# A change to a kernel

A Trainium2 kernel in raw Bass. Each change is traced through the code before it is run; then its result is given, and at the end why.

## The inputs

From the reference program:

~~~python
kernel_name = 'mk_gnn_preln_d2_gnn_r32_069f83'
~~~

The reference program's inputs, by name, type and shape:

~~~text
x: float32 [3125, 256]
src: int32 [50000]
dst: int32 [50000]
edge_type_16: int32 [50000]
edge_weight1: float32 [50000, 1]
L0_gnn_W_pool: float32 [256, 256]
L0_gnn_b_pool: float32 [256]
L0_gnn_W_self: float32 [256, 256]
L0_gnn_b_self: float32 [256]
L0_gnn_W_neigh: float32 [256, 256]
L0_gnn_b_neigh: float32 [256]
L1_gnn_task_embedding: float32 [256]
L1_gnn_edge_emb: float32 [16, 256]
L1_gnn_msg_W: float32 [256, 256]
L1_gnn_msg_b: float32 [256]
L1_gnn_att_W1: float32 [1024, 256]
L1_gnn_att_b1: float32 [256]
L1_gnn_att_W2: float32 [256, 1]
L1_gnn_att_b2: float32 [1]
L1_gnn_edge_scale: float32 []
L1_gnn_ma_W1: float32 [256, 512]
L1_gnn_ma_b1: float32 [512]
L1_gnn_ma_W2: float32 [512, 512]
L1_gnn_ma_b2: float32 [512]
L1_gnn_up_W1: float32 [512, 256]
L1_gnn_up_b1: float32 [256]
L1_gnn_up_W2: float32 [256, 256]
L1_gnn_up_b2: float32 [256]
L1_gnn_ua_W1: float32 [256, 512]
L1_gnn_ua_b1: float32 [512]
L1_gnn_ua_W2: float32 [512, 512]
L1_gnn_ua_b2: float32 [512]
L1_gnn_ln_g: float32 [256]
L1_gnn_ln_b: float32 [256]
~~~

## The kernel

This version passes the check below. Parts that the changes do not touch are left out, as marked.

~~~python
import concourse.bass as bass
from concourse import mybir
from contextlib import ExitStack
from itertools import count
def gnn_two_layers(nc, A, out):
    fp32, bf16, i32 = mybir.dt.float32, mybir.dt.bfloat16, mybir.dt.int32
    ALU, ACT, AX = mybir.AluOpType, mybir.ActivationFunctionType, mybir.AxisListType
    P = 128
    N, D = A["x"].shape
    E = A["src"].shape[0]
    TY = A["L1_gnn_edge_emb"].shape[0]
    WIN = P - TY
    NT = -(-N // WIN)
    LAST = N - (NT - 1) * WIN
    GN = 4
    NG = NT // GN
    assert NG * GN == NT and D == 2 * P
    ROW = 512
# ... lines 19 to 22 left out
    AW = D + TY
    SG = 4
# ... lines 25 to 30 left out
    NEG = 3.0e38
    GW = SG * P
    CH = -(-E // P)
    CL = E - (P - 1) * CH
    BJ = 8
    NBJ = -(-CH // BJ)
# ... lines 37 to 41 left out
    hist_d = nc.dram_tensor("hist_d", [P * CH + 1 + P, D], fp32, kind="Internal").ap()
# ... lines 43 to 61 left out
    with top:
# ... lines 63 to 66 left out
        acc = sbt("acc", [P, NT * AW], fp32)
# ... lines 68 to 74 left out
        up = sbt("up", [P, NT * D], fp32)
# ... lines 76 to 86 left out
        def bank(b, n=1):
            return ps[:, b * 512:(b + n) * 512]
# ... lines 89 to 108 left out
        with b1:
# ... lines 110 to 174 left out
            def _(eng):
# ... lines 176 to 190 left out
                for i in range(NG):
                    for n, (k0, k1) in enumerate(halves_of(i)):
                        eng.wait_ge(hpo_ready, i + n + 1)
                        rows = slice((i * GN + k0) * WIN, (i * GN + k1) * WIN)
# ... lines 195 to 200 left out
            def _(eng):
# ... lines 202 to 208 left out
                def root(i):
                    eng.wait_ge(var_ready, i + 1)
                    eng.activation(sd[:, i * GN:(i + 1) * GN], ve[:, i * GN:(i + 1) * GN], ACT.Sqrt).then_inc(sd_ready, 1)
                root(0)
                for i in range(NG + 2):
                    if i + 1 < NG:
                        root(i + 1)
                    if i < NG:
                        eng.wait_ge(nb_ready, i + 1)
                        for t in tiles(i):
                            ins = eng.activation(up[0:WIN, t * D:(t + 1) * D], x[:, t * D:(t + 1) * D], ACT.Relu,
# ... lines 220 to 243 left out
            def _(eng):
# ... lines 245 to 253 left out
                for i in range(NG + 1):
                    if i < NG:
                        eng.wait_ge(h_ready, i + 1)
                        to = bank(2 * (i % 2), 2)
                        for k in range(GN):
                            for hf in range(2):
                                at = (i * GN + k) * D + hf * P
                                ins = eng.transpose(to[:, k * 256 + hf * WIN:k * 256 + (hf + 1) * WIN],
                                                    up[0:WIN, at:at + P], ident[0:WIN, 0:WIN])
# ... lines 263 to 278 left out
            def _(eng):
# ... lines 280 to 291 left out
                eng.tensor_scalar(wrap[:, :], pcol[:, :], float(WIN), float(-WIN), ALU.is_ge, ALU.mult).then_inc(io_read, 1)
# ... lines 293 to 305 left out
                def scales(i):
                    g = slice(i * GN, (i + 1) * GN)
# ... lines 308 to 310 left out
                    eng.scalar_tensor_tensor(out=nb[:, g], in0=mv3[:, g, 0], scalar=-1.0, in1=rs[:, g],
                                             op0=ALU.mult, op1=ALU.mult).then_inc(nb_ready, 1)
# ... lines 313 to 331 left out
            return 0 <= g < NGR
        def wait(eng, sem, n):
            if n > 0:
                eng.wait_ge(sem, n)
        def over_groups(step, ring, lag):
            for g in range(NGR + lag):
                step(g, g % ring, g // ring)
        load_no = count()
        def windows(eng, g):
            n = next(load_no)
            regs = [eng.alloc_register(name=f"win{n}_{k}") for k in range(SG)]
            eng.load(regs, wins[0:1, g * SG:(g + 1) * SG])
# ... lines 344 to 350 stand in the diff
            SMALL.append(SMALL[-1] + cols_of)
        assert SMALL[-1] <= NT * AW and SMALL[0] <= 13 * ROW
# ... lines 353 to 363 stand in the diff
            def s(name, shape, dt):
                return sbt(name, shape, dt, b2)
            def s2(name, shape, dt, n=2):
                return [sbt(f"{name}{r}", shape, dt, b2) for r in range(n)]
            second_sems = []
            def sem2(name):
                second_sems.append(nc.alloc_semaphore(name))
                return second_sems[-1]
            RINGG = 6
            RINGH = 2
            own = s("own", [P, CH], fp32)
            low = s("low", [P, CH], fp32)
# ... lines 376 to 383 left out
            first_state = s("first_state", [P, D], fp32)
            zrow = s("zrow", [1, D], fp32)
            node_hot = s2("node_hot", [P, BJ * WIN], bf16, 6)
            win_hot = s2("win_hot", [P, BJ * NT], bf16, 6)
            cnt_n = s("cnt_n", [WIN, NT], fp32)
            end_f = s("end_f", [WIN, NT], fp32)
            end_z = s("end_z", [WIN, NT], fp32)
            end_t = s("end_t", [WIN, NT], fp32)
            end_0 = s("end_0", [WIN, NT], fp32)
            zeros_n = s("zeros_n", [WIN, NT], fp32)
            tied_b = s("tied_b", [P, WIN], fp32)
            tied_w = s("tied_w", [P, NT], fp32)
# ... lines 396 to 402 stand in the diff
            nat_ii = acc[0:ER, 0:3 * ROW].bitcast(i32)
            nat_f = acc[0:ER, 5 * ROW:6 * ROW]
            fld = acc[0:ER, 8 * ROW:(8 + FLD) * ROW]
            junk = acc[:, 13 * ROW:14 * ROW]
            cnt = s("cnt", [ER, NT + 1], fp32)
            j_i = s("j_i", [NGR, SG], i32)
            jf = s("jf", [NGR, SG], fp32)
            s_f = s("s_f", [NGR, NT + 1], fp32)
            nsl = s("nsl", [NGR, NT], fp32)
            nsl_i = s("nsl_i", [NGR, NT], i32)
            zero = s("zero", [NGR, NT], fp32)
            cum = s("cum", [NGR, NT], fp32)
# ... lines 415 to 421 left out
            maw1, maw2, uaw1, uaw2 = (acc[:, a * D:b * D] for a, b in ((0, 4), (4, 12), (12, 16), (16, 24)))
            vw, taskB, c1B, embT = (up[:, a:b] for a, b in ((0, 512), (736, 768), (768, 800), (800, 832)))
            ab1, emb, rsb, rres = (up[0:TY, a:a + D] for a in (1024, 1280, 1536, 1792))
            rres2 = up[0:TY, 2048:2304]
            msgw, msgwT = (up[:, a * D:b * D] for a, b in ((24, 26), (26, 28)))
            ngot = [sem2(f"ngot{r}") for r in range(4)]
# ... lines 428 to 438 left out
            tied_ready = sem2("tied_ready")
# ... lines 440 to 500 left out
            J_LAST = B0 + NBJ * BS
            J_END = J_LAST + LATE
            J_END1 = J_END + LATE + 2
            def at(j, first, stride, n):
                return (j - first) // stride if j >= first and (j - first) % stride == 0 and (j - first) // stride < n else None
# ... lines 506 to 526 left out
            def _(eng):
# ... lines 528 to 534 left out
                for f, name in ((1, "dst"), (0, "src"), (2, "edge_type_16")):
                    to = nat_ii[:, f * ROW:(f + 1) * ROW]
                    eng.dma_start(to[0:main, :], A[name][0:main * ROW].rearrange("(p e) -> p e", e=ROW)).then_inc(edges_in, 16)
                    for r in range(main, ER):
                        n = min(ROW, E - r * ROW)
                        eng.dma_start(to[r:r + 1, 0:n], A[name][r * ROW:r * ROW + n].rearrange("(p e) -> p e", p=1)).then_inc(edges_in, 16)
                eng.wait_ge(link_set, 1)
                eng.dma_start(link_d.rearrange("(p o) -> p o", o=1), edge[:, 6:7]).then_inc(link_out, 16)
                eng.dma_start(hist_d[P * CH:P * CH + 1, :], zrow[:, :]).then_inc(link_out, 16)
# ... lines 544 to 547 left out
                for q in range(NHJ):
                    for j0, j1 in stores(q):
                        eng.wait_ge(stepped, j1)
                        eng.dma_start(hist_d[0:P * CH, :].rearrange("(p j) f -> p (j f)", p=P)[:, j0 * D:j1 * D],
# ... lines 552 to 584 left out
            def _(eng):
# ... lines 586 to 588 left out
                for q in range(NGJ):
                    if q >= RINGG:
                        eng.wait_ge(gw_ready, (q - RINGG + 1) * GJ)
                    for j in range(q * GJ, min(CH, (q + 1) * GJ)):
                        eng.indirect_dma_start(row_at(j), None, hp_d[:, :],
                                               bass.IndirectOffsetOnAxis(ap=chain_src[:, j:j + 1], axis=0)).then_inc(got[q % RINGG], 16)
                    if q == 0:
                        eng.iota(j_i[:, :], [[1, SG]], base=0, channel_multiplier=SG).then_inc(io_set2, 1)
                        eng.iota(run_i[:, :], [[0, 1]], base=1, channel_multiplier=1).then_inc(io_set2, 1)
                for r in range(RINGH):
                    eng.wait_ge(saved[r], 16 * sum(len(stores(q)) for q in range(r, NHJ, RINGH)))
                eng.wait_ge(link_out, 32)
# ... lines 601 to 607 stand in the diff
            def _(eng):
                def first_layer(n, b1s):
                    eng.wait_ge(vec_ready, n + 1)
                    for f in range(4):
                        ins = eng.activation(v1[:, n * 4 + f:n * 4 + f + 1], bank(4 + n)[:, f:f + 1], ACT.Gelu, bias=b1s[:, f:f + 1])
                    ins.then_inc(vec_taken, 1)
                def second_layer(n, b2s):
                    eng.wait_ge(vec_ready, 3 + n)
                    for f in range(4):
                        ins = eng.activation(v2[:, n * 4 + f:n * 4 + f + 1], bank(6 + n)[:, f:f + 1], ACT.Identity, bias=b2s[:, f:f + 1])
                    ins.then_inc(vec_taken, 1)
                    eng.wait_ge(vec_taken, 3 + n)
# ... lines 620 to 624 left out
                for j in range(CH):
# ... lines 626 to 631 left out
                    i = at(j, X_PUT, XS, NG)
# ... lines 633 to 645 left out
                eng.activation(carry, bank(5)[:, 0:D], ACT.Copy).then_inc(carried, 1)
            @block.tensor
            def _(eng):
# ... lines 649 to 655 left out
                def turn_h(i):
                    if i >= 1:
                        eng.wait_ge(hT_ready, i)
                    for k in range(GN):
                        for hf in range(2):
                            c = (i * GN + k) * D + hf * P
                            ins = eng.transpose(bank(4, 2)[:, k * 256 + hf * WIN:k * 256 + (hf + 1) * WIN],
                                                up[0:WIN, c:c + P], ident[0:WIN, 0:WIN])
                    ins.then_inc(t_ready, 1)
# ... lines 665 to 742 left out
                for j in range(CH):
                    i = at(j, X0, XS, NG)
                    if i is not None:
                        turn_h(i)
                    i = at(j, X_MM, XS, NG)
# ... lines 748 to 765 left out
                    q = at(j, B0, BS, NBJ)
# ... lines 767 to 786 left out
            def _(eng):
                step = count(1)
                def after(ins):
                    ins.then_inc(prep, 1)
                    eng.wait_ge(prep, next(step))
# ... lines 792 to 797 left out
                eng.memset(smask[:, 0:1], -NEG)
# ... lines 799 to 801 left out
                after(eng.tensor_scalar(smask[:, 1:CH], off[:, 0:CH - 1], -NEG, None, ALU.mult))
                eng.tensor_tensor(edge[:, 2:3], own[:, 0:1], edge[:, 0:1], ALU.is_equal)
                eng.tensor_tensor(edge[:, 3:4], own[:, 0:1], own[:, CH - 1:CH], ALU.is_equal)
                after(eng.tensor_scalar(edge[:, 4:5], edge[:, 10:11], -1.0, 1.0, ALU.mult, ALU.add))
                eng.tensor_tensor(edge[:, 5:6], edge[:, 2:3], edge[:, 3:4], ALU.mult)
                after(eng.tensor_tensor(edge[:, 7:8], edge[:, 3:4], edge[:, 4:5], ALU.mult))
                eng.tensor_scalar(edge[:, 6:7], edge[:, 5:6], -1.0, NEG, ALU.add, ALU.mult).then_inc(link_set, 1)
                after(eng.tensor_scalar(edge[:, 7:8], edge[:, 7:8], -1.0, 1.0, ALU.mult, ALU.add))
                after(eng.tensor_tensor(edge[:, 8:9], edge[:, 7:8], edge[:, 2:3], ALU.mult))
# ... lines 811 to 819 left out
                def set_pads():
# ... lines 821 to 823 left out
                    eng.tensor_scalar(n3[:, 0, :].rearrange("p (a e) -> p a e", e=P), bc(iof[0:ER, :], ROW // P), float(N // P), None,
                                      ALU.mult).then_inc(pads_set, 1)
# ... lines 826 to 828 left out
                def split_nodes(part):
                    if part == 0:
                        after(eng.tensor_scalar(quo[:, :], own[:, :], 1.0 / WIN, 0.5 / WIN - 0.5, ALU.mult, ALU.add))
                        after(eng.tensor_copy(part_i[:, :], quo[:, :]))
                    if part == 1:
                        after(eng.tensor_copy(quo[:, :], part_i[:, :]))
                        after(eng.scalar_tensor_tensor(out=low[:, :], in0=quo[:, :], scalar=float(-WIN), in1=own[:, :],
                                                       op0=ALU.mult, op1=ALU.add))
# ... lines 837 to 839 left out
                    if part == 3:
                        after(eng.tensor_scalar(off[:, :], low[:, :], float(WIN), None, ALU.is_ge))
                        after(eng.tensor_tensor(quo[:, :], quo[:, :], off[:, :], ALU.add))
                    if part == 4:
                        after(eng.scalar_tensor_tensor(out=low[:, :], in0=quo[:, :], scalar=float(-WIN), in1=own[:, :],
                                                       op0=ALU.mult, op1=ALU.add))
# ... lines 846 to 853 left out
                def count_window(w):
                    if w > 1:
                        eng.wait_ge(cnt_ready, w - 1)
                    eng.tensor_scalar(junk[0:ER, :], nat_f, float(w * WIN), 0.0,
                                      ALU.is_lt, ALU.add, accum_out=cnt[:, w:w + 1]).then_inc(cnt_ready, 1)
                def slots(part):
# ... lines 860 to 864 left out
                    if part == 1:
                        after(eng.tensor_tensor(nsl[:, :], s_f[:, 1:NT + 1], s_f[:, 0:NT], ALU.subtract))
                        after(eng.tensor_scalar(nsl_i[:, :], nsl[:, :], float(P - 1), None, ALU.add))
# ... lines 868 to 870 left out
                    if part == 2:
                        for k in range(SG):
                            eng.tensor_scalar(junk[0:NGR, k * NT:(k + 1) * NT], cum[:, :], jf[:, k:k + 1], 0.0, ALU.is_le, ALU.add,
                                              accum_out=wf[:, k:k + 1])
                            ins = eng.scalar_tensor_tensor(out=junk[0:NGR, 128 + k * NT:128 + (k + 1) * NT], in0=cum[:, :],
                                                           scalar=jf[:, k:k + 1], in1=nsl[:, :], op0=ALU.is_le, op1=ALU.mult,
                                                           accum_out=cp[:, k:k + 1])
                        after(ins)
                    if part == 3:
                        for k in range(SG):
                            ins = eng.scalar_tensor_tensor(out=junk[0:NGR, 256 + k * (NT + 1):256 + (k + 1) * (NT + 1)], in0=iof[0:NGR, 0:NT + 1],
                                                           scalar=wf[:, k:k + 1], in1=s_f[:, :], op0=ALU.is_equal, op1=ALU.mult,
                                                           accum_out=sb0[:, k:k + 1])
                        eng.tensor_scalar(w0, wf[:, :], float(WIN), None, ALU.mult).then_inc(w0_ready, 1)
                        eng.tensor_scalar(w_i[:, :], wf[:, :], float(NT - 1), None, ALU.min)
                        after(eng.tensor_tensor(cp[:, :], jf[:, :], cp[:, :], ALU.subtract))
                        after(eng.scalar_tensor_tensor(out=sb0[:, :], in0=cp[:, :], scalar=float(P), in1=sb0[:, :],
                                                       op0=ALU.mult, op1=ALU.add))
                        eng.tensor_scalar(want[0:NGR, :], sb0[:, :], float(E), float(FLD), ALU.min, ALU.mult).then_inc(want_ready, 1)
                def batch(q):
# ... lines 891 to 895 left out
                    jj = slice(q * BJ, q * BJ + n)
# ... lines 897 to 900 left out
                def weights(part):
# ... lines 902 to 908 left out
                    if part == 1:
                        eng.wait_ge(gain_ready, 2)
                        after(eng.tensor_scalar(gain[:, :], gain[:, :], 0.5, 1.0, ALU.mult, ALU.add))
                        eng.tensor_tensor(v3[:, :], gain[:, 0:2], gain[:, 2:4], ALU.mult)
                        ins = eng.tensor_tensor(c1[:, :], msgb, gain[:, 0:2], ALU.mult)
                        after(ins)
                        after(eng.tensor_tensor(c1[:, :], c1[:, :], v2[:, 2:4], ALU.add))
                        after(eng.tensor_tensor(c1[:, :], c1[:, :], gain[:, 2:4], ALU.mult))
                        for k in range(2):
                            ins = eng.tensor_copy(c1B[:, k * TY:(k + 1) * TY], c1[:, k:k + 1].to_broadcast([P, TY]))
                        for k in range(2):
                            ins = eng.tensor_scalar(vw[:, k * D:(k + 1) * D], upw1[:, (2 + k) * D:(3 + k) * D], v3[:, k:k + 1], None, ALU.mult)
# ... lines 921 to 939 left out
                def tie():
                    first = slice(0, 1)
# ... lines 942 to 944 left out
                    eng.tensor_scalar(off[:, :], own[:, :], own[:, first], 0.0, ALU.is_equal, ALU.add, accum_out=edge[:, 12:13])
                    after(eng.tensor_scalar(tied_w[:, :], iof[:, 0:NT], edge[:, 9:10], edge[:, 8:9], ALU.is_equal, ALU.mult))
                    eng.tensor_scalar(tied_n[:, :], tied_w[:, :], edge[:, 11:12], None, ALU.mult)
                    after(eng.scalar_tensor_tensor(out=edge[:, 13:14], in0=edge[:, 11:12], scalar=float(CH), in1=edge[:, 12:13],
                                                   op0=ALU.mult, op1=ALU.add))
                    eng.tensor_scalar(first_end[:, :], edge[:, 13:14], float(-(CH + 1)), None, ALU.add)
                def ends(part):
                    if part == 0:
                        eng.wait_ge(hot_used, NBJ)
                        eng.tensor_copy(cnt_n[:, :], bank(2)[0:WIN, 0:NT]).then_inc(cnt_taken, 1)
                    if part == 1:
# ... lines 956 to 962 stand in the diff
                        after(eng.tensor_tensor(end_f[:, :], bank(0)[0:WIN, 0:NT], end_f[:, :], ALU.add))
                    if part == 2:
                        eng.tensor_scalar(end_z[:, :], cnt_n[:, :], 0.0, None, ALU.is_equal)
                        after(eng.tensor_scalar(end_t[:, :], end_f[:, :], -1.0, float(P * CH + 1), ALU.mult, ALU.add))
# ... lines 967 to 974 stand in the diff
                        eng.tensor_copy(end_i, end_f[:, :]).then_inc(ends_out, 1)
                set_pads()
                for j in range(CH):
                    chain(j)
                    if 2 <= j < 7:
                        split_nodes(j - 2)
                    if j == 7:
                        tie()
                    if j == J_NAT:
                        fields()
                    if J_CNT <= j < J_CNT + NT:
                        count_window(j - J_CNT + 1)
                    i = at(j, X_ADD, XS, NG)
# ... lines 988 to 996 left out
                        weights(j - J_TYPE - LATE - 2)
                    if j == J_GAIN:
                        weights(1)
                    if j == J_MC:
                        weights(4)
                    if j == J_EM + 2:
                        weights(5)
                    q = at(j, B0, BS, NBJ)
                    if q is not None:
                        batch(q)
                    if j == J_END:
# ... lines 1008 to 1014 stand in the diff
                eng.wait_ge(link_in, 16)
                eng.wait_ge(turned, 1)
                for hf in range(2):
# ... lines 1018 to 1024 stand in the diff
        qw = sbt("qw", [P, NT * 3 * D], bf16)
        qw3 = qw[:, :].rearrange("p (w c) -> p w c", w=NT)
        lng = sbt("lng", [WIN, D], fp32)
        power = sbt("power", [WIN, 8], fp32)
        b34 = ExitStack()
        with b34:
            def s(name, shape, dt):
                return sbt(name, shape, dt, b34)
            def sem(name):
                return b34.enter_context(nc.semaphore(name))
            RING = 6
            LAG = 3
            KG = 2
# ... lines 1038 to 1040 left out
            h, hb, ngb = ([gbuf[0:WIN, (4 + 2 * n + r) * GN * D:(5 + 2 * n + r) * GN * D] for r in range(2)] for n in range(3))
# ... lines 1042 to 1051 left out
            upb2, lnb, st, mv, ve, rs, nb = (acc[0:WIN, a:b] for a, b in zip(SMALL[:-2], SMALL[1:-1]))
            st3 = st.rearrange("p (t c) -> p t c", t=NT)
            mv3 = mv.rearrange("p (t c) -> p t c", t=NT)
            chosen = sem("chosen")
            mended = sem("mended")
            mend_out = sem("mend_out")
            merged = sem("merged")
# ... lines 1059 to 1062 left out
            n_ready = sem("n_ready")
# ... lines 1064 to 1103 left out
            acc3 = acc[:, 0:NT * AW].rearrange("p (w c) -> p w c", c=AW)
# ... lines 1105 to 1109 left out
            def nodes(n0, n1, half):
                return up[:, half * NT * WIN + n0:half * NT * WIN + n1]
# ... lines 1112 to 1114 left out
            def tiles_of(i):
                first, last = i * GN * WIN // P, (i + 1) * GN * WIN // P
                return range(first, last if i < NG - 1 else -(-NM // P))
            def nodes_in(m):
                return min(P, NM - m * P)
            def by_act(i):
                return sum((len(tiles_of(n)) + 1) // 2 for n in range(i))
            def by_vec(i):
                return sum(len(tiles_of(n)) // 2 for n in range(i))
            def slots_in(g):
                return min(SG, USED - g * SG)
            def gath3(r):
                return gath[r].rearrange("p (k c) -> p k c", k=SG)
            def node_rows_of(i):
                return first_rows(i) if i < 2 else ngb[i % 2]
            QE = 1
            qf = qw[:, QE * GN * (3 * D):].bitcast(fp32)
            o_row = GW * FLD
            nat = qf[0:NGR, 0:o_row]
            nat3 = nat.rearrange("p (e f) -> p e f", f=FLD)
            row_n, row_t = (qf[0:NGR, c:c + GW // 2].bitcast(bf16) for c in (o_row, o_row + GW // 2))
            REC_AT, FLD_AT, COL_AT = 2, 4, NG - 1
            def q_pair(u):
                return rows_by_k(bank((2 if u // 2 < QE else 2 * (u // 2 % 2)) + u % 2)[0:WIN, :])
            def q_part(u, part):
                return qw3[0:WIN, 2 * u:2 * u + 2, part * D:(part + 1) * D]
            def q_left(u):
# ... lines 1142 to 1147 stand in the diff
                return [(0, len(tiles_of(i)))] if i < NG - 1 else [(0, 2), (2, 3), (3, 4)]
            assert len(tiles_of(NG - 1)) == GN and max(len(tiles_of(i)) for i in range(NG)) <= GN
            def put_all(eng):
                for r in range(2):
                    eng.wait_ge(hb_out[r], 16 * len(range(r, NG, 2)))
                    eng.wait_ge(pm_out[r], 16 * sum(len(pm_parts(i)) for i in range(r, NG, 2)))
            @block.sync
            def _(eng):
                eng.wait_ge(mended, 1)
                eng.dma_start(hist_d[P * CH + 1:P * CH + 1 + P, :], mend).then_inc(mend_out, 16)
                eng.wait_ge(ngot[1], 16 * GN)
                eng.dma_start(upb2, prow(A["L1_gnn_up_b2"], WIN)).then_inc(consts_in, 16)
                eng.dma_start(lnb, prow(A["L1_gnn_ln_b"], WIN)).then_inc(consts_in, 16)
                eng.dma_start(lng[:, :], prow(A["L1_gnn_ln_g"], WIN)).then_inc(consts_in, 16)
                for i in range(NG):
                    rows = slice(i * GN * WIN, (i + 1) * GN * WIN)
# ... lines 1164 to 1181 left out
                eng.wait_ge(n_ready, NG)
# ... lines 1183 to 1193 left out
                put_all(eng)
            @block.gpsimd
            def _(eng):
                def root(i):
                    g = slice(i * GN, (i + 1) * GN)
                    eng.wait_ge(var_ready, i + 1)
                    eng.tensor_tensor(rs[:, g], ve[:, g], power[:, 0:GN], ALU.pow).then_inc(rs_ready, 1)
                eng.memset(power[:, :], -0.5).then_inc(power_set, 1)
                eng.wait_ge(power_set, 1)
                eng.wait_ge(fld_out, 16)
                eng.wait_ge(want_ready, 1)
                eng.wait_ge(want_in, 16)
# ... lines 1206 to 1214 stand in the diff
                        node_rows(eng, i + 2, ngb[i % 2])
                    root(i)
                eng.wait_ge(n_ready, NG)
                eng.wait_ge(hb_ready, NG)
                eng.wait_ge(x_biased, NG)
                eng.memset(acc[0:WIN, :], 0.0).then_inc(acc_zero, 1)
                eng.wait_ge(n_turned, NG)
                eng.wait_ge(t_ready, NG)
                put_all(eng)
                eng.wait_ge(cols_taken, FLD)
                for g in range(NGR):
                    if g == RING - 1:
                        eng.wait_ge(q_ready, 2 * NG)
                    if g >= RING:
                        eng.wait_ge(sums_ready, (g - RING + 1) * SG)
                    for k in range(slots_in(g)):
                        eng.indirect_dma_start(gath3(g % RING)[:, k, 0:2 * D], None, pm_d[:, :],
                                               bass.IndirectOffsetOnAxis(ap=srcs[:, g * SG + k:g * SG + k + 1], axis=0))\
# ... lines 1233 to 1248 stand in the diff
                    for k in range(GN):
                        for hf in range(2):
# ... lines 1251 to 1266 stand in the diff
                        eng.wait_ge(pm_a, by_act(i - 1) + 1)
                        eng.wait_ge(pm_v, by_vec(i - 1) + 1)
                    for k in range(GN):
                        for hf in range(2):
                            ins = eng.transpose(bank(4, 2)[:, k * 256 + hf * WIN:k * 256 + (hf + 1) * WIN],
                                                h[i % 2][:, k * D + hf * P:k * D + hf * P + P], ident[0:WIN, 0:WIN])
                    ins.then_inc(t_ready, 1)
                def messages(i):
                    eng.wait_ge(hT_ready, i + 1)
                    for k, m in enumerate(tiles_of(i)):
                        if i >= 1 and k == 2:
                            eng.wait_ge(pm_a, by_act(i))
# ... lines 1279 to 1286 left out
                def keys_q(i):
                    if i >= 2:
                        eng.wait_ge(q_res, 2 * (i - 1))
                    if i < QE:
                        eng.wait_ge(n_put, min(NG, i + 4))
                        wait(eng, q_res, 2 * i)
                    for k in range(GN):
                        at = (i * GN + k) * WIN
                        for hf in range(2):
                            ins = eng.matmul(q_bank(i)[0:WIN, k * D:(k + 1) * D], nodes(at, at + WIN, hf),
                                             attw[:, (2 + hf) * D:(3 + hf) * D], start=hf == 0, stop=hf == 1)
                        if k % 2 == 1:
                            ins.then_inc(q_ready, 1)
                def turn_fields():
                    eng.wait_ge(n_put, NG)
                    eng.wait_ge(x1_ready, NG)
                    eng.wait_ge(flds_ready, 1)
                    for f, b in enumerate((2, 3, 0)):
                        for k in range(SG):
                            ins = eng.transpose(bank(b)[:, k * NGR:(k + 1) * NGR],
                                                nat3[:, k * P:(k + 1) * P, f], ident[0:NGR, 0:NGR])
                        ins.then_inc(cols_ready, 1)
# ... lines 1309 to 1330 stand in the diff
                for i in range(QE, NG):
                    keys_q(i)
                eng.wait_ge(q_low, 2 * NG)
                eng.wait_ge(pm_a, by_act(NG))
                eng.wait_ge(pm_v, by_vec(NG))
                def edge_step(g, r, n):
                    if has(g):
                        w = windows(eng, g)
                        wait(eng, logit_ready, g - 1)
                        if pair_of(g - 1) is not None:
                            eng.wait_ge(u_out, pair_of(g - 1) + 1)
                        eng.wait_ge(hot_ready, g + 1)
                        eng.wait_ge(got[r], n * (16 * SG) + 16 * slots_in(g))
                        for k in range(slots_in(g)):
                            to = bank(2 * (g % 2), 2)[:, k * D:(k + 1) * D]
                            for part in range(3):
                                eng.matmul(to, hot[g % 2][:, k * P:(k + 1) * P],
                                           qw[:, bass.ds(w[k] * (3 * D) + part * D, D)], start=part == 0, stop=False)
                            ins = eng.matmul(to, ident[:, :], gath3(r)[:, k, 0:D], start=False, stop=True)
# ... lines 1350 to 1354 left out
                    if p is not None:
                        eng.wait_ge(logit_ready, g)
                        for f in range(2):
                            to = bank(2 * ((g + 1) % 2))[:, f * ACW0:(f + 1) * ACW0]
                            for hf in range(2):
                                ins = eng.matmul(to, upw1[:, hf * D + f * P:hf * D + (f + 1) * P],
# ... lines 1361 to 1374 left out
                keep_warm(8, 2 * ((NGR - 2) % 2))
            @block.scalar
            def _(eng):
                def put_n(i):
                    eng.wait_ge(n_turned, i + 1)
                    eng.activation(acc[:, i * GN * ACW0:(i + 1) * GN * ACW0].rearrange("p (k c) -> p k c", k=GN),
# ... lines 1381 to 1407 left out
                for i in range(NG):
                    if i + 2 < NG:
                        put_n(i + 2)
                    if 2 <= i <= QE + 1:
# ... lines 1412 to 1417 left out
                    if 1 <= i <= QE:
# ... lines 1419 to 1422 left out
                for u in range(2 * QE, 2 * NG + 1):
                    if u < 2 * NG:
                        q_high(u)
                    if u > 2 * QE:
                        q_middle(u - 1)
                eng.wait_ge(one_set, 1)
                def edge_step(g, r, n):
# ... lines 1430 to 1442 left out
                    if has(g - 1):
                        q = (g - 1) % 3
                        eng.wait_ge(logit_ready, g)
                        eng.activation(logit[q][:, :], logit[q][:, :], ACT.Tanh, bias=b2c[:, :]).then_inc(delta_ready, 1)
                        eng.wait_ge(delta_ready, g)
                        eng.activation(logit[q][:, :], logit[q][:, :], ACT.Identity, scale=esc[:, :], bias=onec).then_inc(ew_ready, 1)
                        eng.wait_ge(ew_ready, g)
                        eng.wait_ge(match_ready, g)
                        for k in range(slots_in(g - 1)):
                            at = place[q][:, k * WIN:(k + 1) * WIN]
                            ins = eng.activation(at, at, ACT.Copy, scale=logit[q][:, k:k + 1])
                        ins.then_inc(place_ready, 1)
                over_groups(edge_step, RING, 1)
# ... lines 1456 to 1468 stand in the diff
                    eng.tensor_tensor(mend, mend, carry, ALU.max).then_inc(mended, 1)
                def rows_x(i):
                    eng.wait_ge(n_ready, i + 1)
                    xg = x[:, i * GN * D:(i + 1) * GN * D]
                    eng.tensor_tensor(xg, bank(0, 2)[0:WIN, :], xg, ALU.add).then_inc(x1_ready, 1)
                    eng.wait_ge(x1_ready, i + 1)
                    for t in range(i * GN, (i + 1) * GN):
                        ins = eng.bn_stats(st3[:, t, :], x[:, t * D:(t + 1) * D])
                    ins.then_inc(bn, 1)
                    eng.wait_ge(bn, 2 * i + 1)
                    for t in range(i * GN, (i + 1) * GN):
                        ins = eng.bn_aggr(mv3[:, t, :], st3[:, t, :])
                    ins.then_inc(bn, 1)
                    eng.wait_ge(bn, 2 * i + 2)
                    g = slice(i * GN, (i + 1) * GN)
                    eng.tensor_scalar(ve[:, g], mv3[:, g, 1], 1e-5, None, ALU.add).then_inc(var_ready, 1)
                def shifts(i):
                    g = slice(i * GN, (i + 1) * GN)
                    eng.wait_ge(rs_ready, i + 1)
                    eng.scalar_tensor_tensor(out=nb[:, g], in0=mv3[:, g, 0], scalar=-1.0, in1=rs[:, g],
                                             op0=ALU.mult, op1=ALU.mult).then_inc(nb_ready, 1)
# ... lines 1490 to 1515 left out
                    eng.tensor_copy(row_t, nat3[:, :, 2]).then_inc(rows_ready, 2)
                def take_fields():
                    for f, b in enumerate((2, 3, 0)):
                        eng.wait_ge(cols_ready, f + 1)
                        src = bank(b)[:, 0:SG * NGR].rearrange("p (k g) -> p g k", k=SG)
                        to = srcs[:, :].rearrange("p (g k) -> p g k", k=SG) if f == 0 else edgef4[:, :, {2: 0, 1: 1}[f], :]
                        eng.tensor_copy(to, src).then_inc(cols_taken, 1)
                def q_residue(u):
                    wait(eng, q_low, u - 1)
                    eng.wait_ge(q_hi, u + 1)
                    eng.tensor_tensor(q_left(u), q_pair(u), q_part(u, 0), ALU.subtract).then_inc(q_res, 1)
# ... lines 1527 to 1533 stand in the diff
                for i in range(NG):
                    if i == COL_AT:
                        take_fields()
                    eng.wait_ge(t_ready, i + 1)
                    for hf in range(2):
                        ins = eng.tensor_copy(nodes(i * GN * WIN, (i + 1) * GN * WIN, hf).rearrange("p (k n) -> p k n", k=GN),
                                              bank(4, 2).rearrange("p (k c) -> p k c", k=GN)[:, :, hf * WIN:(hf + 1) * WIN])
                    ins.then_inc(hT_ready, 1)
                    if i + 1 < NG:
                        rows_x(i + 1)
                    if 2 <= i <= QE + 1:
# ... lines 1545 to 1553 left out
                    if 1 <= i <= QE:
# ... lines 1555 to 1558 left out
                def match_keys(g):
                    n, at = g // KG, g % KG * GW
                    eng.wait_ge(key_in[n % 2], (n // 2 + 1) * 32)
                    eng.tensor_tensor(hot[g % 2], key[n % 2][:, at:at + GW], pnum.to_broadcast([P, GW]), ALU.is_equal).then_inc(hot_ready, 1)
# ... lines 1563 to 1567 left out
                for u in range(2 * QE, 2 * NG + 1):
# ... lines 1569 to 1572 left out
                    if u > 2 * QE:
# ... lines 1574 to 1578 left out
                def edge_step(g, r, n):
# ... lines 1580 to 1582 left out
                    def add_sum(k):
                        if k < here:
                            to = acc[0:WIN, bass.ds(w[k] * AW, AW)]
                            eng.wait_ge(sums_ready, (g - LAG) * SG + k + 1)
                            wait(eng, summed, (g - LAG) * SG + k)
                            eng.tensor_tensor(to, bank(4 + k)[0:WIN, 0:AW], to, ALU.add).then_inc(summed, 1)
# ... lines 1589 to 1602 left out
                    if has(g):
                        for k in range(slots_in(g)):
# ... lines 1605 to 1607 left out
                            ins = eng.tensor_tensor_reduce(gath3(r)[:, k, 0:D], zk, w2b[:, :], 1.0, 0.0, ALU.mult, ALU.add, logit[r % 3][:, k:k + 1])
# ... lines 1609 to 1611 left out
        with b5:
# ... lines 1613 to 1676 left out
            def _(eng):
                for i in range(NG):
                    g = slice(i * GN, (i + 1) * GN)
# ... lines 1680 to 1682 left out
            def _(eng):
                def keep_warm(n):
                    for _ in range(n):
                        eng.matmul(bank(6)[:, 0:P], ident[:, :], ident[:, :], start=True, stop=True)
                def turn_types(i):
# ... lines 1688 to 1691 left out
                    for k in range(GN):
                        at = (i * GN + k) * AW + AW - P
                        ins = eng.matmul(bank(i % 2)[:, k * WIN:(k + 1) * WIN], acc[0:WIN, at:at + P],
                                         ident[0:WIN, 0:WIN], start=True, stop=True)
                    ins.then_inc(tt_ps, 1)
                def update(i):
                    eng.wait_ge(dg_ready, i + 1)
                    for f in range(2):
                        if i >= 1:
                            eng.wait_ge(u_ready, 2 * i - 1 + f)
                        to = bank(2 + f)
                        for k in range(GN):
                            at = (i * GN + k) * AW + f * P
                            ins = eng.matmul(to[:, k * WIN:(k + 1) * WIN], acc[:, at:at + P],
# ... lines 1706 to 1717 left out
                keep_warm(14)
                turn_types(0)
                turn_types(1)
                keep_warm(6)
# ... lines 1722 to 1763 left out
            def _(eng):
                a4 = acc[0:WIN, 0:NT * AW].rearrange("p (w c) -> p w c", c=AW)[:, :, D:AW]
# ... lines 1766 to 1771 left out
                eng.tensor_tensor(a4, a4, bi(rd[:, :], TY), ALU.mult).then_inc(scaled, 1)
                def update(i):
                    if i >= 2:
                        eng.wait_ge(y_ps, i - 1)
                    for f in range(2):
                        eng.wait_ge(u_ps, 2 * i + f + 1)
                        own_u = up[:, f * NT * WIN + i * GW4:f * NT * WIN + (i + 1) * GW4].rearrange("p (k n) -> p k n", k=GN)
# ... lines 1779 to 1781 left out
                def rows_y(i):
# ... lines 1783 to 1797 left out
                    g = slice(i * GN, (i + 1) * GN)
                    eng.tensor_scalar(ve[:, g], mv3[:, g, 1], 1e-5, None, ALU.add).then_inc(var_ready, 1)
                def shifts(i):
                    g = slice(i * GN, (i + 1) * GN)
                    eng.wait_ge(rs_ready, i + 1)
                    eng.scalar_tensor_tensor(out=nb[:, g], in0=mv3[:, g, 0], scalar=-1.0, in1=rs[:, g],
                                             op0=ALU.mult, op1=ALU.mult).then_inc(nb_ready, 1)
                def put(i):
                    for n, (k0, k1) in enumerate(parts[i]):
# ... lines 1807 to 1809 left out
                        eng.tensor_tensor(y3, y3, bc(lng[:, :], k1 - k0), ALU.mult).then_inc(gained, 1)
# ... lines 1811 to 1843 left out
~~~

## The check

Each version is built for the chip and then run in the instruction-level simulator with its race detector on. The run must end, and the outputs must be finite and agree with the reference within bounds. A version can fail by a data race, a semaphore race, a deadlock, NaN or inf, wrong values, a read of memory that it has not written, or a refusal by the build. The simulator fills memory that was never written with NaN and refuses most reads of bytes that still belong to an earlier tile.

## Change 1, to the kernel above

~~~diff
--- before.py
+++ after.py
@@ -344,7 +344,8 @@
             return [eng.snap(r, donate=True, min_val=0, max_val=NT - 1) for r in regs]
         after_nt = NT * ACW0
         carry = acc[:, after_nt:after_nt + D]
-        keep = acc[0:WIN, after_nt + D:after_nt + D + GN]
+        TG = 2
+        keep = acc[0:WIN, after_nt + D:after_nt + D + TG * GN]
         end_i = acc[0:WIN, after_nt + D + NT:after_nt + D + 2 * NT].bitcast(i32)
         SMALL = [after_nt + D + 2 * NT]
         for cols_of in (D, D, NT * 6, NT * 2, NT, NT, NT, SG):
@@ -353,11 +354,11 @@
         w0 = acc[0:NGR, SMALL[-2]:SMALL[-1]]
         def first_rows(i):
             return up[0:WIN, i * GN * D:(i + 1) * GN * D]
-        mend = up[:, 3072:3072 + D]
+        mend = up[:, 3584:3584 + D]
         def node_rows(eng, i, to):
             for k in range(GN):
                 t = i * GN + k
-                eng.indirect_dma_start(to[:, k * D:(k + 1) * D], None, hist_d[:, :] if i else hist_d[0:P * CH + 1, :],
+                eng.indirect_dma_start(to[:, k * D:(k + 1) * D], None, hist_d[:, :] if i >= TG else hist_d[0:P * CH + 1, :],
                                        bass.IndirectOffsetOnAxis(ap=end_i[:, t:t + 1], axis=0)).then_inc(ngot[i % 4], 16)
         b2 = ExitStack()
         with b2:
@@ -396,7 +397,7 @@
             tied_n = s("tied_n", [P, NT], fp32)
             run_i = s("run_i", [P, 1], i32)
             first_end = s("first_end", [P, 1], i32)
-            tied = up[:, 2560:2560 + GN * WIN]
+            tied = up[:, 2560:2560 + TG * GN * WIN]
             link = s("link", [P, P], fp32)
             run = s("run", [P, 2 * (P + 1)], fp32)
             hT = s2("hT_s", [P, GN * 2 * WIN], fp32)
@@ -601,7 +602,8 @@
                 eng.wait_ge(ends_out, 1)
                 eng.wait_ge(tps, 5)
                 eng.wait_ge(em_taken, 1)
-                node_rows(eng, 0, first_rows(0))
+                for i in range(TG):
+                    node_rows(eng, i, first_rows(i))
                 eng.indirect_dma_start(mend, None, hist_d[0:P * CH + 1, :],
                                        bass.IndirectOffsetOnAxis(ap=first_end[:, 0:1], axis=0)).then_inc(mend_in, 16)
             @block.scalar
@@ -956,7 +958,7 @@
                         eng.wait_ge(ends_in, 1)
                         tie_n = bank(0)[0:WIN, 2 * NT:3 * NT]
                         after(eng.tensor_scalar(end_0[:, :], tie_n, 0.0, None, ALU.is_gt))
-                        eng.tensor_scalar(keep, end_0[:, 0:GN], -1.0, NEG, ALU.add, ALU.mult)
+                        eng.tensor_scalar(keep, end_0[:, 0:TG * GN], -1.0, NEG, ALU.add, ALU.mult)
                         after(eng.tensor_copy(end_t[:, :], bank(0)[0:WIN, NT:2 * NT]))
                         after(eng.tensor_tensor_scan(end_f[:, :], end_t[:, :], zeros_n[:, :], 0.0, ALU.add, ALU.add))
                         after(eng.tensor_tensor(end_f[:, :], end_f[:, :], end_t[:, :], ALU.subtract))
@@ -967,8 +969,8 @@
                         after(eng.tensor_tensor(end_t[:, :], end_t[:, :], end_z[:, :], ALU.mult))
                         after(eng.scalar_tensor_tensor(out=end_f[:, :], in0=end_f[:, :], scalar=-1.0, in1=end_t[:, :],
                                                        op0=ALU.add, op1=ALU.add))
-                        late = slice(GN, NT)
-                        after(eng.scalar_tensor_tensor(out=end_t[:, late], in0=bank(0)[0:WIN, 2 * NT + GN:3 * NT], scalar=float(P * CH),
+                        late = slice(TG * GN, NT)
+                        after(eng.scalar_tensor_tensor(out=end_t[:, late], in0=bank(0)[0:WIN, 2 * NT + TG * GN:3 * NT], scalar=float(P * CH),
                                                        in1=end_f[:, late], op0=ALU.add, op1=ALU.subtract))
                         after(eng.tensor_tensor(end_t[:, late], end_t[:, late], end_0[:, late], ALU.mult))
                         after(eng.tensor_tensor(end_f[:, late], end_f[:, late], end_t[:, late], ALU.add))
@@ -1008,7 +1010,7 @@
                         ends(0)
                     if j - J_END1 in range(2):
                         ends(1 + j - J_END1)
-                    t = at(j, J_LAST, 1, GN)
+                    t = at(j, J_LAST, 1, TG * GN)
                     if t is not None:
                         ins = eng.tensor_scalar(tied[:, t * WIN:(t + 1) * WIN], tied_b[:, :], tied_w[:, t:t + 1], None, ALU.mult)
                         ins.then_inc(tied_ready, 1)
@@ -1018,7 +1020,7 @@
                     o = hf * (P + 1)
                     eng.tensor_tensor_scan(run[:, o + 1:o + P + 1], link[:, :], bank(4)[:, hf * P:(hf + 1) * P], -NEG,
                                            ALU.add, ALU.max).then_inc(ran, 1)
-                eng.wait_ge(tied_ready, GN)
+                eng.wait_ge(tied_ready, TG * GN)
             for old in first_sems:
                 nc.release_semaphore(old)
         chains.close()
@@ -1142,6 +1144,8 @@
                 return qr3[:, 2 * (u % 2):2 * (u % 2) + 2, :]
             def q_bank(i):
                 return bank(2, 2) if i < QE else bank(2 * (i % 2), 2)
+            def choose_bank(i):
+                return bank(0, 2) if i == 0 else bank(6, 2)
             def rows_by_k(t):
                 return t.rearrange("p (k d) -> p k d", k=GN)
             def pm_parts(i):
@@ -1206,9 +1210,10 @@
                 for k in range(SG):
                     eng.indirect_dma_start(nat[:, k * P * FLD:(k + 1) * P * FLD], None, slots_d,
                                            bass.IndirectOffsetOnAxis(ap=want[0:NGR, k:k + 1], axis=0)).then_inc(nat_in, 16)
+                root(0)
                 eng.wait_ge(mend_out, 16)
-                node_rows(eng, 1, first_rows(1))
-                for i in range(NG):
+                node_rows(eng, 2, ngb[0])
+                for i in range(1, NG):
                     if i + 2 < NG:
                         if i >= 2:
                             eng.wait_ge(n_turned, i + 1)
@@ -1233,16 +1238,17 @@
                            .then_inc(got[g % RING], 16)
             @block.tensor
             def _(eng):
-                def choose():
+                def choose(i):
                     for k in range(GN):
-                        t = k
-                        ins = eng.matmul(bank(0, 2)[0:WIN, k * D:(k + 1) * D], tied[:, t * WIN:(t + 1) * WIN], carry, start=True, stop=True)
+                        t = i * GN + k
+                        ins = eng.matmul(choose_bank(i)[0:WIN, k * D:(k + 1) * D], tied[:, t * WIN:(t + 1) * WIN], carry, start=True, stop=True)
                     ins.then_inc(chosen, 1)
                 def turn_n(i):
-                    if i == 0:
-                        eng.wait_ge(merged, 1)
+                    if i < TG:
+                        eng.wait_ge(merged, i + 1)
                     else:
                         eng.wait_ge(ngot[i % 4], (i // 4 + 1) * (16 * GN))
+                    if i > 0:
                         eng.wait_ge(n_put, i)
                     if 4 <= i < QE + 4:
                         eng.wait_ge(q_res, 2 * (i - 3))
@@ -1251,16 +1257,17 @@
                             ins = eng.transpose(bank(2, 2)[:, k * 256 + hf * WIN:k * 256 + (hf + 1) * WIN],
                                                 node_rows_of(i)[:, k * D + hf * P:k * D + hf * P + P], ident[0:WIN, 0:WIN])
                     ins.then_inc(n_turned, 1)
-                def neigh(i):
+                def neigh(i, ks=range(GN)):
                     eng.wait_ge(n_put, i + 1)
                     if i >= 1:
                         eng.wait_ge(x1_ready, i)
-                    for k in range(GN):
+                    for k in ks:
                         for hf in range(2):
                             at = (i * GN + k) * ACW0 + hf * WIN
                             ins = eng.matmul(bank(0, 2)[0:WIN, k * D:(k + 1) * D], acc[:, at:at + WIN],
                                              wn[:, hf * D:(hf + 1) * D], start=hf == 0, stop=hf == 1)
-                    ins.then_inc(n_ready, 1)
+                    if ks[-1] == GN - 1:
+                        ins.then_inc(n_ready, 1)
                 def turn_h(i):
                     eng.wait_ge(h_ready, i + 1)
                     if i >= 1:
@@ -1309,22 +1316,27 @@
                 def keep_warm(n, b=6):
                     for _ in range(n):
                         eng.matmul(bank(b)[:, 0:P], ident[:, :], ident[:, :], start=True, stop=True)
-                choose()
-                keep_warm(12)
+                choose(0)
+                choose(1)
+                keep_warm(9, 5)
                 turn_n(0)
                 neigh(0)
-                keep_warm(10)
                 turn_n(1)
                 neigh(1)
+                turn_h(0)
+                turn_n(2)
                 for i in range(NG):
-                    if i == COL_AT:
-                        turn_fields()
-                    turn_h(i)
-                    if i + 2 < NG:
-                        turn_n(i + 2)
                     messages(i)
                     if i + 2 < NG:
-                        neigh(i + 2)
+                        neigh(i + 2, range(0, 2))
+                    if i + 1 < NG:
+                        turn_h(i + 1)
+                    if i + 2 < NG:
+                        neigh(i + 2, range(2, GN))
+                    if i + 3 < NG:
+                        turn_n(i + 3)
+                    if i + 1 == COL_AT:
+                        turn_fields()
                     if 1 <= i <= QE:
                         keys_q(i - 1)
                 eng.wait_ge(cols_taken, FLD)
@@ -1456,13 +1468,13 @@
             @block.vector
             def _(eng):
                 eng.memset(onec, 1.0).then_inc(one_set, 1)
-                def merge():
-                    eng.wait_ge(ngot[0], 16 * GN)
-                    eng.wait_ge(chosen, 1)
+                def merge(i):
+                    eng.wait_ge(ngot[i], 16 * GN)
+                    eng.wait_ge(chosen, i + 1)
                     for k in range(GN):
-                        nk = node_rows_of(0)[:, k * D:(k + 1) * D]
-                        ins = eng.scalar_tensor_tensor(out=nk, in0=bank(0, 2)[0:WIN, k * D:(k + 1) * D],
-                                                       scalar=keep[:, k:k + 1], in1=nk, op0=ALU.add, op1=ALU.max)
+                        nk = node_rows_of(i)[:, k * D:(k + 1) * D]
+                        ins = eng.scalar_tensor_tensor(out=nk, in0=choose_bank(i)[0:WIN, k * D:(k + 1) * D],
+                                                       scalar=keep[:, i * GN + k:i * GN + k + 1], in1=nk, op0=ALU.add, op1=ALU.max)
                     ins.then_inc(merged, 1)
                 def mend_rows():
                     eng.wait_ge(mend_in, 16)
@@ -1527,7 +1539,8 @@
                 def q_lowest(u):
                     eng.wait_ge(q_mid, u + 1)
                     eng.tensor_tensor(q_part(u, 2), q_left(u), q_part(u, 1), ALU.subtract).then_inc(q_low, 1)
-                merge()
+                merge(0)
+                merge(1)
                 mend_rows()
                 rows_x(0)
                 shifts(0)
~~~

### Trace

1. The diff in order:
 - `TG = 2`; `keep` grows from 4 to 8 columns.
 - `mend` moves from `up` 3072 to 3584, and the full `hist_d` view is used only for `i >= TG`.
 - `tied` grows to `TG * GN * WIN` columns.
 - gpsimd gathers groups 0 and 1 in the chain block.
 - `keep`, `late` and the tied loop are scaled by TG; the final `tied_ready` wait is 8.
 - `choose_bank(1)` is banks 6-7.
 - gpsimd runs `root(0)` before the `mend_out` wait, gathers group 2, then loops from 1.
 - tensor: `choose(i)`, new waits in `turn_n`, `neigh` split by `ks`, `keep_warm(9, 5)`, and a reordered main loop.
 - vector: `merge(0)` and `merge(1)`.

2. Sizes. `c1B` holds `2*TY` columns in 768:800, so TY=16 and WIN=112. `msgwT` ends at column `28*D` of `up`, whose width is `NT*D`, so NT>=28 and NG>=7. The slots in `junk` put `4*NT` before column 128, so NT<=32.

3. `keep` and `end_i`. `keep` takes 8 columns after `carry`, and `end_i` starts NT>=28 columns after it. There is no overlap.

4. Does the new `tied`/`mend` layout collide? With WIN=112, `tied` is 2560:3456 and `mend` is 3584:3840, which are disjoint. For NT=28, `nodes(..., 1)` starts at 3136, so group 0 writes 3136:3584 over part of `tied`. Its copy waits `t_ready` 1, and `turn_h(0)` follows both `choose` calls on TensorE, where the Trainium skill's TensorE page states that matmuls complete in program order. Group 1 writes 3584:4032 over `mend`. It waits `t_ready` 2, and `turn_h(1)` comes after `turn_n(2)`, which waits `ngot[2]`. Those gathers are issued after `eng.wait_ge(mend_out, 16)`, so the store has landed. Closed.

5. Early gather into `first_rows(1)`, `up` 1024:2048. It covers `ab1`, `emb`, `rsb` and `rres`. The gathers follow `ends_out`, `tps` 5 and `em_taken`. The last readers of those four are in left-out lines, so nothing printed shows a race. The indices of windows 4 to 7 are no longer moved by `late`, so they stay inside the short `hist_d` view, and `merge(1)` applies the carry to them.

6. Does `tied_ready` reach 8? The writes run at `j = J_LAST + t` for t in 0..7. `ends(2)` already needs `J_END1 + 1 = J_LAST + 2*LATE + 3 < CH`. LATE is left out; LATE>=2 would suffice. No fault is shown.

7. PSUM for choose and merge. `choose(0)` writes banks 0-1 and `choose(1)` banks 6-7. `keep_warm(9, 5)` writes bank 5, last read by the scalar copy that produced `carry`; `choose` reads `carry` earlier on the same queue. `neigh(0)` rewrites banks 0-1 after `n_put` 1, which follows `n_turned` 1 and `merged` 1. `messages(0)` waits `hT_ready` 1, which vector gives after `merge(1)`. No conflict.

8. Startup waits. `turn_n(0)` needs `merged` 1, `neigh(0)` needs `n_put` 1, and `rows_x(0)` then gives `var_ready` 1. `root(0)` now precedes the `mend_out` wait, so `rs_ready` 1 arrives without group 2. `turn_h(0)` can be met, and `turn_n(2)` then waits for gathers issued after `mend_out`. No cycle there.

9. `neigh` split. `range(0, 2)[-1]` is 1 and gives no increment; `range(2, 4)[-1]` is 3 and gives one. `turn_h(i+1)` in between needs `h_ready` i+2, whose row group needs `n_ready` i+2 from the earlier `neigh(i+1)`. The half-finished group is not in that chain. Closed.

10. The new main loop against `keys_q`. First trips on TensorE:
 - i=0: `messages(0)`, `neigh(2)` first half, `turn_h(1)`, `neigh(2)` second half, `turn_n(3)`. No `keys_q`, because the test is `1 <= i <= QE`.
 - i=1: `messages(1)`, `neigh(3)` first half, `turn_h(2)`, `neigh(3)` second half, `turn_n(4)`, and only then `keys_q(0)`.
 - i=2: would go on to `turn_n(5)`.

11. What does `turn_n(4)` wait for? `if 4 <= i < QE + 4: eng.wait_ge(q_res, 2 * (i - 3))`. With QE=1 and i=4 the test holds and the wait is `q_res >= 2`. NG>=7 makes `i + 3 < NG` true at i=1, so the call is made.

12. Who raises `q_res`? The printed producer is `q_residue(u)`, which first does `eng.wait_ge(q_hi, u + 1)` and then subtracts from the PSUM pair `q_pair(u)`. That pair is the output of `keys_q(u // 2)`, whose matmuls raise `q_ready`. For u=0 and 1 this is `keys_q(0)` in banks 2-3. The body of `q_high` is left out, but its input can only be the key product that TensorE has not yet issued.

13. Could `keys_q(0)` have been issued earlier? In the printed code its calls are the one under `1 <= i <= QE`, at i=1, and the loop over `range(QE, NG)`, which starts at 1. In the old order, i=1 ended with `keys_q(0)` and `turn_n(4)` came at i=2, so the wait could be met. The new loop moves `turn_n` a trip earlier and leaves `keys_q` last. TensorE stops at `q_res >= 2`, while the matmuls leading to those increments stand behind it on the same queue. The reorder window described by the Trainium skill's TensorE page only pulls weight loads ahead, so the matmuls cannot pass.

14. Remaining: gpsimd. At i=2 it waits `n_turned` 3, given by the `turn_n(2)` before the loop, then gathers group 4 into `ngb[0]`. The gathers are not the blockage.

15. Weighing. The TensorE cycle is met on every schedule: `turn_n(4)` → `q_res` 2 → `q_hi` → `keys_q(0)` → `turn_n(4)`. The unseen lines behind steps 5 and 6 give only weak possibilities. The forecast is a hang in the second trip of the tensor loop.

Verdict before the run: it deadlocks (chance of passing: 4 in 100).

### Result

The version deadlocked.

~~~text
DeadlockException: Deadlock detected!
simulate(): machine quiescent with 58 timeline(s) still parked — deadlock:
  core 0 I-18095: parked on SemWait { wait: SyncWait { sync_type: semaphore, id: 221, ant_name: Some("q_ready_h"), wait_mode: sem_ge_imm, wait_value: Some(1), wait_reg: None }, receive_overhead_ns: 8 }
  core 0 I-19807: parked on SemWait { wait: SyncWait { sync_type: semaphore, id: 222, ant_name: Some("q_hi_h"), wait_mode: sem_ge_imm, wait_value: Some(1), wait_reg: None }, receive_overhead_ns: 7 }
[cut]
~~~

## Trying a fix

Steps 10 to 13 found this fault. The message parks one timeline on `q_ready_h` at value 1 and another on `q_hi_h` at value 1: no key product of `keys_q(0)` was issued, because `turn_n(4)` stands before it on TensorE, waiting `q_res` 2. The remaining parked timelines are cut.

~~~diff
--- before.py
+++ after.py
@@ -1330,4 +1330,6 @@
                     if i + 2 < NG:
                         neigh(i + 2, range(0, 2))
+                    if 1 <= i <= QE:
+                        keys_q(i - 1)
                     if i + 1 < NG:
                         turn_h(i + 1)
@@ -1338,6 +1340,4 @@
                     if i + 1 == COL_AT:
                         turn_fields()
-                    if 1 <= i <= QE:
-                        keys_q(i - 1)
                 eng.wait_ge(cols_taken, FLD)
                 for i in range(QE, NG):
~~~

`keys_q(0)` now waits only for `n_put` 4, which the first half of `neigh(3)` already awaited, and `turn_n(3)` has been drained from banks 2-3. Before `turn_n(4)` TensorE has issued the same work as in the old order, so `q_res` 2 can arrive. Going before `turn_h(2)` also covers an `h_ready` 3 queued behind `q_high`. The risk left is a hidden race over the larger `tied`, the moved `mend` or the early gathers, whose neighbours are partly left out. Chance of passing: 86 in 100.

The patched version passed the check.

The run confirms that the order is met from `keys_q(0)` to the end and shows no second fault; the patched version was not run on a chip. The patch cures the fault: no wait, count or bank changes. The whole change stays, with `keys_q(0)` now between the first half of `neigh(3)` and `turn_h(2)`. That an `h_ready` 3 might queue behind `q_high` was a guess at left-out lines, and placing the call after `turn_h(2)` was not tried.

## Why change 1 failed

The rule comes from the code: a wait cannot be met by work issued after it on its own queue. In the kernel before the change the loop called `turn_n(4)` at `i == 2`, after `keys_q(0)` at `i == 1`, so its wait for `q_res` 2 could be met. A chip would hang too: the Trainium skill's page on debugging hangs names unsatisfiable waits as a cause.

The trace in hindsight. The forecast was right, and steps 10 to 13 decided it; they hold. Step 4 places `nodes` for NT=28 only, while step 2 stops at NT<=32. The printed code closes that gap: `neigh` reads two blocks of WIN per `ACW0`, so ACW0 is at least 224, and `SMALL[0] <= 13 * ROW` then allows no more than 28 windows. Step 4 therefore covers the only case, and the patched version, which keeps those lines, agrees. Step 12 rested on the left-out body of `q_high`; the message supports it. It also passes over `wait(eng, q_low, u - 1)`, which stands first in `q_residue` but asks for nothing when u is 0 or 1. Steps 5 and 6 left doubts on hidden readers and `LATE`; the pass of the patched version, which keeps those lines, settles them in the simulator.

To carry over. When a software-pipelined loop moves a stage one trip earlier, recheck each wait inside that stage, those guarded by an index included: whatever the awaited count needs from the same queue, directly or through other engines, must still be issued before the wait.
